# A change to a kernel

A Trainium2 kernel in Tile. Each change is traced through the code before it is run; then its result is given, and at the end why.

## The reference

~~~python
import numpy as np
import jax
import jax.numpy as jnp
def _softmax(x, axis=-1):
    return jax.nn.softmax(x, axis=axis)
def _gelu(x):
    return jax.nn.gelu(x, approximate=True)
def _silu(x):
    return jax.nn.silu(x)
def _sigmoid(x):
    return jax.nn.sigmoid(x)
def _layernorm(x, axis=-1, eps=1e-5):
    m = jnp.mean(x, axis=axis, keepdims=True)
    v = jnp.var(x, axis=axis, keepdims=True)
    return (x - m) / jnp.sqrt(v + eps)
def _scatter_add(tgt, idx, src, axis=0):
    return tgt.at[idx].add(src)
def _segment_sum(src, seg, n):
    return jax.ops.segment_sum(src, seg, n)
kernel_name = 'mk_adj_preln_d1_adj_256_ff77d3'
def setup_inputs(seed: int = 0):
    np.random.seed(seed)
    _w = jnp.asarray
    def _rec_inputs():
        import jax
        import jax.numpy as jnp
        _gk = jax.random.key(seed)
        x = 7.22e-05 + 1 * jax.random.normal(jax.random.fold_in(_gk, 1), (64, 256, 256), jnp.float32)
        _a = jax.random.bernoulli(jax.random.fold_in(_gk, 2), 0.0625, (64, 256, 256))
        _a = jnp.logical_or(_a, jnp.swapaxes(_a, -1, -2))
        _a = jnp.logical_or(_a, jnp.eye(256, dtype=bool))
        _af = _a.astype(jnp.float32)
        adj = _af
        return x, adj
    x, adj = _rec_inputs()
    def _L0_gnn_setup():
        import jax, jax.numpy as jnp
        import numpy as np
        from jax import lax
        DIM = 256
        EPS = 1e-05
        def _bn(h, g, b, m, v):
            scale = g / jnp.sqrt(v + EPS)
            return h * scale[None, :, None] + (b - m * scale)[None, :, None]
        def _conv1d(h, w, pad):
            return lax.conv_general_dilated(h, w, window_strides=(1,), padding=[(pad, pad)], dimension_numbers=('NCH', 'OIH', 'NCH'))
        key = jax.random.key(seed)
        ks = jax.random.split(key, 16)
        bs, n, d = (16, 2048, DIM)
        s = 0.05
        return {'x': jax.random.normal(ks[0], (bs, n, d), jnp.float32), 'mask': jnp.ones((bs, n, n), jnp.float32), 'w_se': jax.random.normal(ks[1], (3, d), jnp.float32) * s, 'b_se': jnp.zeros((3,), jnp.float32), 'conv1_w': jax.random.normal(ks[2], (d, d, 1), jnp.float32) * s, 'bn1_g': jnp.ones((d,), jnp.float32), 'bn1_b': jnp.zeros((d,), jnp.float32), 'bn1_m': jnp.zeros((d,), jnp.float32), 'bn1_v': jnp.ones((d,), jnp.float32), 'conv2_w': jax.random.normal(ks[3], (d, d, 17), jnp.float32) * s, 'bn2_g': jnp.ones((d,), jnp.float32), 'bn2_b': jnp.zeros((d,), jnp.float32), 'bn2_m': jnp.zeros((d,), jnp.float32), 'bn2_v': jnp.ones((d,), jnp.float32), 'w_msg': jax.random.normal(ks[4], (d, d), jnp.float32) * s, 'b_msg': jnp.zeros((d,), jnp.float32), 'w_ih': jax.random.normal(ks[5], (3 * d, 2 * d), jnp.float32) * s, 'b_ih': jnp.zeros((3 * d,), jnp.float32), 'w_hh': jax.random.normal(ks[6], (3 * d, d), jnp.float32) * s, 'b_hh': jnp.zeros((3 * d,), jnp.float32)}
    _L0_gnn_all = _L0_gnn_setup()
    _L0_gnn_in = {k: v for k, v in _L0_gnn_all.items() if k in ('w_se', 'b_se', 'conv1_w', 'bn1_g', 'bn1_b', 'bn1_m', 'bn1_v', 'conv2_w', 'bn2_g', 'bn2_b', 'bn2_m', 'bn2_v', 'w_msg', 'b_msg', 'w_ih', 'b_ih', 'w_hh', 'b_hh', )}
    del _L0_gnn_all
    return {
        "x": x,
        "adj": adj,
        "L0_gnn_w_se": _L0_gnn_in["w_se"],
        "L0_gnn_b_se": _L0_gnn_in["b_se"],
        "L0_gnn_conv1_w": _L0_gnn_in["conv1_w"],
        "L0_gnn_bn1_g": _L0_gnn_in["bn1_g"],
        "L0_gnn_bn1_b": _L0_gnn_in["bn1_b"],
        "L0_gnn_bn1_m": _L0_gnn_in["bn1_m"],
        "L0_gnn_bn1_v": _L0_gnn_in["bn1_v"],
        "L0_gnn_conv2_w": _L0_gnn_in["conv2_w"],
        "L0_gnn_bn2_g": _L0_gnn_in["bn2_g"],
        "L0_gnn_bn2_b": _L0_gnn_in["bn2_b"],
        "L0_gnn_bn2_m": _L0_gnn_in["bn2_m"],
        "L0_gnn_bn2_v": _L0_gnn_in["bn2_v"],
        "L0_gnn_w_msg": _L0_gnn_in["w_msg"],
        "L0_gnn_b_msg": _L0_gnn_in["b_msg"],
        "L0_gnn_w_ih": _L0_gnn_in["w_ih"],
        "L0_gnn_b_ih": _L0_gnn_in["b_ih"],
        "L0_gnn_w_hh": _L0_gnn_in["w_hh"],
        "L0_gnn_b_hh": _L0_gnn_in["b_hh"],
    }
def reference(x, adj, L0_gnn_w_se, L0_gnn_b_se, L0_gnn_conv1_w, L0_gnn_bn1_g, L0_gnn_bn1_b, L0_gnn_bn1_m, L0_gnn_bn1_v, L0_gnn_conv2_w, L0_gnn_bn2_g, L0_gnn_bn2_b, L0_gnn_bn2_m, L0_gnn_bn2_v, L0_gnn_w_msg, L0_gnn_b_msg, L0_gnn_w_ih, L0_gnn_b_ih, L0_gnn_w_hh, L0_gnn_b_hh):
    import jax
    import jax.numpy as jnp
    def _L0_gnn_ref(x, mask, w_se, b_se, conv1_w, bn1_g, bn1_b, bn1_m, bn1_v, conv2_w, bn2_g, bn2_b, bn2_m, bn2_v, w_msg, b_msg, w_ih, b_ih, w_hh, b_hh):
        import jax, jax.numpy as jnp
        import numpy as np
        from jax import lax
        DIM = 256
        EPS = 1e-05
        def _bn(h, g, b, m, v):
            scale = g / jnp.sqrt(v + EPS)
            return h * scale[None, :, None] + (b - m * scale)[None, :, None]
        def _conv1d(h, w, pad):
            return lax.conv_general_dilated(h, w, window_strides=(1,), padding=[(pad, pad)], dimension_numbers=('NCH', 'OIH', 'NCH'))
        d = x.shape[-1]
        xc = jnp.transpose(x, (0, 2, 1))
        h = _bn(_conv1d(xc, conv1_w, 0), bn1_g, bn1_b, bn1_m, bn1_v)
        h = jax.nn.relu(h)
        h = _bn(_conv1d(h, conv2_w, 8), bn2_g, bn2_b, bn2_m, bn2_v)
        x_conv = jnp.transpose(jax.nn.relu(h + xc), (0, 2, 1))
        s = x @ w_se.T + b_se
        sq = jnp.sum(s * s, axis=-1)
        dist = sq[:, :, None] + sq[:, None, :] - 2.0 * jnp.einsum('bnd,bmd->bnm', s, s)
        A = jnp.exp(-dist) * mask
        msg = jax.nn.relu(x @ w_msg.T + b_msg)
        x_nmp = jnp.einsum('bnm,bmd->bnd', A, msg)
        x_in = jnp.concatenate([x_conv, x_nmp], axis=-1)
        gi = x_in @ w_ih.T + b_ih
        gh = x @ w_hh.T + b_hh
        gi_r, gi_z, gi_n = (gi[..., :d], gi[..., d:2 * d], gi[..., 2 * d:])
        gh_r, gh_z, gh_n = (gh[..., :d], gh[..., d:2 * d], gh[..., 2 * d:])
        r = jax.nn.sigmoid(gi_r + gh_r)
        z = jax.nn.sigmoid(gi_z + gh_z)
        nn_ = jnp.tanh(gi_n + r * gh_n)
        return (1.0 - z) * nn_ + z * x
    h = jnp.maximum(_layernorm(x, axis=-1), 0.0)
    x = x + _L0_gnn_ref(h, adj, L0_gnn_w_se, L0_gnn_b_se, L0_gnn_conv1_w, L0_gnn_bn1_g, L0_gnn_bn1_b, L0_gnn_bn1_m, L0_gnn_bn1_v, L0_gnn_conv2_w, L0_gnn_bn2_g, L0_gnn_bn2_b, L0_gnn_bn2_m, L0_gnn_bn2_v, L0_gnn_w_msg, L0_gnn_b_msg, L0_gnn_w_ih, L0_gnn_b_ih, L0_gnn_w_hh, L0_gnn_b_hh)
    return x
~~~

## The kernel

This version passes the check below. Parts that the changes do not touch are left out, as marked.

~~~python
from collections import deque
from contextlib import ExitStack
import cmath
import math
import numpy as np
import concourse.bass as bass
import concourse.tile as tile
from concourse import mybir
from concourse.masks import make_identity
from concourse._compat import with_exitstack
FP = mybir.dt.float32
U16 = mybir.dt.uint16
AF = mybir.ActivationFunctionType
ALU = mybir.AluOpType
LN_EPS = 1e-5
BN_EPS = 1e-5
R2 = math.sqrt(0.5)
C8, T8 = math.cos(math.pi / 8), math.tan(math.pi / 8)
C16, T16 = math.cos(math.pi / 16), math.tan(math.pi / 16)
C5, T5 = math.cos(5 * math.pi / 16), math.tan(5 * math.pi / 16)
class Slots:
    def __init__(self, t, A, n, E):
        self.t = t.rearrange("p (a c n e) -> p a c n e", a=A, c=2, n=n)
    def among(self, a, b):
        s = Slots.__new__(Slots)
        s.t = self.t[:, a:b]
        return s
    def __call__(self, c, s, n=1, step=1):
        if c is None:
            v = self.t.rearrange("p a c n e -> p (a c) n e")
        else:
            v = self.t[:, :, c]
        return v[:, :, s:s + step * (n - 1) + 1:step, :]
class Fft:
    def __init__(self, vector, scalar):
        self.v, self.a = vector, scalar
    def stt(self, out, x, s, y):
        self.v.scalar_tensor_tensor(out, x, s, y, op0=ALU.mult, op1=ALU.add)
    def add(self, out, x, y):
        self.v.tensor_add(out, x, y)
    def sub(self, out, x, y):
        self.v.tensor_sub(out, x, y)
    def scale(self, x, s):
        self.a.mul(x, x, s)
# ... lines 45 to 105 left out
    def branch_back(self, Y, T, h):
        t = T5 if h else T16
        b = h // 2
        d = (lambda c, s, n=1: T(c, s, n))
        q = [self.sub(d(0, 0, 2), Y(0, h, 2), Y(1, h, 2)),
             self.sub(d(0, 2, 2), Y(0, h + 4, 2), Y(1, h + 4, 2)),
             self.add(Y(0, h, 2), Y(0, h, 2), Y(1, h, 2)),
             self.add(Y(0, h + 4, 2), Y(0, h + 4, 2), Y(1, h + 4, 2)),
             self.stt(Y(1, h, 2), d(0, 2, 2), t, d(0, 0, 2)),
             self.stt(Y(1, h + 4, 2), d(0, 0, 2), -t, d(0, 2, 2))]
        q += [self.sub(T(0, 0, 2), Y(0, h, 2, 4), Y(0, h + 1, 2, 4)),
              self.sub(T(1, 0), Y(1, h), Y(1, h + 5)),
              self.add(T(1, 1), Y(1, h + 4), Y(1, h + 1)),
              self.add(Y(0, h, 2, 4), Y(0, h, 2, 4), Y(0, h + 1, 2, 4)),
              self.add(Y(1, h), Y(1, h), Y(1, h + 5)),
              self.sub(Y(1, h + 4), Y(1, h + 4), Y(1, h + 1)),
              self.stt(Y(None, h + 1), T(None, 1), T8, T(None, 0)),
              self.stt(Y(None, h + 5), T(None, 0), -T8, T(None, 1))]
        return q
    def odd_back(self, Y, T):
        q = []
        for c, ro in ((0, 1.0), (1, C5 / C16)):
            q += [self.stt(T(c, 0), Y(c, 2), -ro, Y(c, 0)),
                  self.stt(T(c, 2), Y(c, 6), -ro, Y(c, 4)),
                  self.stt(T(c, 1), Y(c, 7), -ro, Y(c, 1)),
                  self.stt(T(c, 3), Y(c, 3), ro, Y(c, 5)),
                  self.stt(Y(c, 0), Y(c, 2), ro, Y(c, 0)),
                  self.stt(Y(c, 4), Y(c, 6), ro, Y(c, 4)),
                  self.stt(Y(c, 1), Y(c, 7), ro, Y(c, 1)),
                  self.stt(Y(c, 5), Y(c, 3), -ro, Y(c, 5))]
        q += [self.add(Y(None, 2, 2), T(None, 0, 2), T(None, 2, 2)),
              self.sub(Y(None, 6, 2), T(None, 2, 2), T(None, 0, 2))]
        return q
    def odd_factors(self, Y):
        return [self.scale(Y(c, s, 2, 4), f) for c, s, f in (
            (0, 1, C8), (1, 0, C16), (1, 1, C16 * C8), (0, 2, R2), (0, 3, R2 * C8), (1, 2, R2 * C16),
            (1, 3, R2 * C16 * C8))]
# ... lines 143 to 156 left out
    def q_factors(self, Y):
        return [self.scale(Y(c, s, 2, 2), f) for c, s, f in ((0, 1, R2), (1, 0, C8), (1, 1, R2 * C8))]
    def p_back(self, Y, T):
        return [self.sub(T(0, 0), Y(1, 4), Y(0, 4)),
# ... lines 161 to 171 left out
                self.sub(Y(0, 6, 2), T(0, 0, 2), Y(0, 6, 2))]
    def join(self, Yu, Yv, T, part):
        yu, yv, t = (lambda s, v=v: v(None, s, 4).rearrange("p (o g) n e -> p o g (n e)", o=2)[:, :, part]
                     for v in (Yu, Yv, T))
        return [self.add(t(0), yu(4), yu(0)),
                self.sub(yu(4), yu(4), yu(0)),
                self.sub(yv(0), t(0), yv(0)),
                self.sub(yv(4), yu(4), yv(4))]
WIDTH = {FP: 4, U16: 2}
class Task:
    __slots__ = ("engine", "call", "cost", "size", "preds", "succs", "late", "first", "begin", "done", "what")
    def __init__(self, engine, call, cost, size, first):
        self.engine, self.call, self.cost, self.size, self.first = engine, call, cost, size, first
        self.preds, self.succs, self.late = set(), [], math.inf
        import sys as _s
        f=_s._getframe(3)
        self.what='/'.join(str(x) for x in (f.f_code.co_name,f.f_lineno,f.f_back.f_code.co_name,f.f_back.f_lineno,f.f_locals.get('i',f.f_back.f_locals.get('i'))))
class Proxy:
    def __init__(self, rec, name):
        self.rec, self.name = rec, name
    def __getattr__(self, op):
        return lambda *args, **kw: self.rec.record(self.name, op, args, kw)
class Recorder:
    LANES = 8
    TURN = 1.9
    CALM = 20.0
    LAG = {"tensor": 0.25, "vector": 0.14, "scalar": 0.16, "gpsimd": 0.2, "sync": 0.0}
    OWN = {"tensor": 0.0, "vector": 0.12, "scalar": 0.12, "gpsimd": 0.1, "sync": 0.0}
    def __init__(self, nc):
        self.nc, self.tasks, self.live, self.masks = nc, [], {}, {}
        self.first, self.planned, self.dma = None, 0, 2.3
        self.lanes = [deque([0.0] * self.LANES) for _ in range(2)]
        self.free = dict.fromkeys(self.LAG, 0.0)
        self.last, self.behind = {}, None
        for name in ("tensor", "vector", "scalar", "gpsimd", "sync"):
            setattr(self, name, Proxy(self, name))
# ... lines 208 to 236 left out
    def run(self, ap):
        n = WIDTH[ap.dtype]
        for step, count in reversed(list(ap.ap)):
            if step * WIDTH[ap.dtype] != n and count > 1:
                break
            n *= count
        return n
    def share(self, *aps):
        dims = [next((n for _, n in ap.ap if n > 1), 1) for ap in aps]
        return max(k for k in range(1, 17) if all(n % k == 0 for n in dims))
    def access(self, k, ap, write):
# ... lines 248 to 259 left out
        self.live[ap.tensor.name] = keep
    def record(self, engine, op, args, kw):
        method = getattr(getattr(self.nc, engine), op)
        out = kw["out"] if "out" in kw else args[0]
# ... lines 264 to 267 left out
        size = 0
# ... lines 269 to 298 left out
        self.last[engine] = k
# ... lines 300 to 307 left out
    def lag(self, u, v):
        return 0.0 if u.size else (self.OWN if u.engine == v.engine else self.LAG)[u.engine]
    def cost(self, t):
        return 3.2 + t.size if t.size else t.cost
    def plan(self, fixed=False):
        T, new = self.tasks, range(self.planned, len(self.tasks))
        self.planned = len(T)
# ... lines 315 to 330 left out
        def enable(k):
            at = max((T[p].done + self.lag(T[p], T[k]) for p in T[k].preds), default=0.0)
            ready[T[k].engine].append((at, k))
# ... lines 334 to 338 left out
        self.pace = 0.0
        def when(e, at, t):
            now = max(free[e], at)
            if t.size:
                now = max(now, self.lanes[e == "gpsimd"][0])
                if e != "gpsimd" and self.pace + self.CALM < t.late < math.inf:
                    now = max(now, self.dma - 1.0)
            return now
        def commit(k, e, at, now):
            t = T[k]
            ready[e].remove((at, k))
# ... lines 350 to 371 left out
        while len(order) < len(new):
            best = []
            for e in ready:
                cand = [(when(e, at, T[k]), T[k].late, k, at) for at, k in ready[e]]
                if cand:
                    now = min(cand)[0]
                    best.append((now, min(c[1:] for c in cand if c[0] <= now + 1e-9), e))
            now, (_, k, at), e = min(best)
            commit(k, e, at, now)
        return order
    def emit(self, fixed=False):
        for k in self.plan(fixed):
            self.tasks[k].call()
ROOTS = [cmath.exp(1j * math.pi * (f + 8 * h + 16 * c) / 16) for f in (1, 5) for c in (0, 1) for h in (0, 1)]
ROOTS += [cmath.exp(1j * math.pi * (f + 8 * c) / 8) for c in (0, 1) for f in (1, 5)]
ROOTS += [cmath.exp(1j * math.pi * (1 + 4 * c) / 4) for c in (0, 1)] + [1j]
def filter_points(bins, taps):
    cols = []
    for n in bins:
        z = [(ROOTS[n] if n < 15 else 1.0) ** (taps - 1 - t) for t in range(taps)]
        if n < 15:
            cols += [[v.real for v in z], [v.imag - v.real for v in z], [-v.real - v.imag for v in z]]
        else:
            cols += [[1.0] * taps, [(-1.0) ** (taps - 1 - t) for t in range(taps)]]
    return np.array(cols, np.float64).T
@with_exitstack
def kernel_body(
    ctx: ExitStack,
    tc: tile.TileContext,
    x: bass.AP,
    adj: bass.AP,
    se_wT: bass.AP,
    se_b: bass.AP,
# ... lines 405 to 415 left out
):
    nc = Recorder(tc.nc)
    P = 128
    B, N, D = x.shape
    G = 2
    GB = 8
    PB = GB // G
    NB = B // GB
    NP = B // G
    DC = D // P
    MC = N // P
    W = G * N
    TAPS = c2_wT.shape[1]
    SE = se_wT.shape[1]
    KD = 3 * SE
    Q = 32
    L = 16
    NW = N // L
    BINS = 16
    assert DC == 2 and MC == 2 and W == 512 and B % GB == 0 and KD <= Q
    assert TAPS == L + 1 and NW == 16
    const = ctx.enter_context(tc.tile_pool(name="const", bufs=1))
    psum = ctx.enter_context(tc.tile_pool(name="psum", bufs=1, space=bass.MemoryType.PSUM))
    dram = ctx.enter_context(tc.tile_pool(name="dram", bufs=1, space=bass.MemoryType.DRAM))
# ... lines 440 to 442 left out
        def __init__(self, tiles):
            self.tiles, self.n = list(tiles), -1
        def __call__(self):
            self.n += 1
            return self.tiles[self.n % len(self.tiles)]
    def keep(name, *dims):
        return const.tile([P, *dims], FP, name=name)
    SL = GB * DC * L * NW
# ... lines 451 to 459 left out
    w_c1 = keep("w_c1", DC, D)
    w_msg = keep("w_msg", DC, D + SE)
    b_msg = keep("b_msg", D + SE)
    Z = keep("z", 2, G * MC, Q)
    ZT = keep("zT", (1 + MC) * P)
    h1 = keep("h1", G * DC, L, NW + 2)
    x_rows, adj_rows = keep("x", G * MC, D), keep("adj", G * MC, N)
    e_tile, msg_tile = keep("e", G, MC, N), keep("msg", G, MC, D + SE)
    hts = Ring(keep(f"hT{k}", DC, W) for k in range(6))
    st, mv, rstd, shift = (Ring(keep(f"{name}{k}", *dims) for k in range(2)) for name, dims in (
        ("st", (G * MC, 6)), ("mv", (G * MC, 2)), ("rstd", (G * MC,)), ("shift", (G * MC,))))
    SLOTS = 9
    WARM = 35
    slots = [keep(f"wb{k}", DC, D) for k in range(SLOTS)]
    aux = Ring(psum.tile([P, W], FP, name=f"aux{k}") for k in range(4))
    acc = Ring(psum.tile([P, 2, W], FP, name=f"acc{k}") for k in range(2))
    Yvt = keep("Yv", SL)
    Yv = Slots(Yvt, GB * DC, L // 2, NW)
    stage_ctx = ExitStack()
    stage = stage_ctx.enter_context(tc.tile_pool(name="stage", bufs=1))
    adjh = keep("adjh", 2 * MC * W // 2).bitcast(U16).rearrange("p (k w) -> p k w", w=W)
    IN = ("h", "xc", "xn")
    U, V = (Slots(t, GB * DC, L // 2, NW) for t in (Ut, Vt))
    PT, Sv, T = (Slots(t, GB * DC, L // 4, NW) for t in (PTt, Svt, Tt))
    Yu = V
    def rows(t, g):
        return t[g].rearrange("(b h c) d -> h b (c d)", h=L // 2, c=MC)
    def row_tile(t, g):
        return t[:, g * MC:(g + 1) * MC, :].rearrange("p c d -> p (c d)")
    def graph(t, g):
        return t[:, g * N:(g + 1) * N]
    def chunk(t, g, c):
        return t[:, g * N + c * P:g * N + (c + 1) * P]
    SPARE = {k + 1: t[:, SL // 4:] for k, t in enumerate((Tt, Svt, PTt))}
    X, ADJ, HT, XNM, STATS = {}, {}, {}, {}, {}
    def load_rows(t, src, i, eng, rows=rows):
        for g in range(G):
            eng.dma_start(out=row_tile(t, g), in_=rows(src, G * i + g))
    def blocks(t, g):
        return t[g].rearrange("(b h c) d -> b h (c d)", h=L // 2, c=MC)
    def load_x(i, eng=nc.sync):
        if i >= NP:
            return
        X[i] = SPARE[i].rearrange("p (q d) -> p q d", d=D) if i in SPARE else x_rows
        load_rows(X[i], x, i, eng, blocks if i <= PB else rows)
    BY_DMA = 4
    ADJD = {}
    def turn_adj(i):
        if i >= NP:
            return
        nc.sync.dma_start_transpose(out=halves, in_=adj[G * i:G * (i + 1)].rearrange("g n m -> (g n) m").bitcast(U16))
        ADJD[i] = halves_d()
        nc.sync.dma_start(out=ADJD[i].rearrange("k p n -> p k n"), in_=halves)
    def load_adj(i, eng=nc.gpsimd):
        if i >= NP:
            return
        if i < BY_DMA:
            load_rows(adj_rows, adj, i, eng)
            return
        for q in range(2 * MC):
            v = ADJD[i].rearrange("k (a h q) n -> q h (k a) n", a=2 * MC, h=L // 2)
            nc.sync.dma_start(out=adjh[:, q], in_=v[q])
    def join_adj(i):
        if not BY_DMA <= i < NP:
            return
        v = adj_rows.bitcast(U16).rearrange("p (g c) (n j) -> p j c g n", g=G, j=2)
        u = adjh.rearrange("p (c j) (g n) -> p j c g n", j=2, g=G)
        for j in range(2):
            nc.scalar.copy(v[:, j], u[:, j])
    halves_d = Ring(dram.tile([2 * MC, P, W], U16, name=f"halves_d{k}") for k in range(6))
    KG = P // TAPS
    NG = -(-P // KG)
    FULL = NG - 1
    MAIN = KG * TAPS // 16 * 16
    PARTS = [(0, FULL // 6), (FULL // 6, FULL // 3), (FULL // 3, FULL)]
    PASSES = [range(0, 6), range(6, 12), range(12, 16)]
    LAST = P - FULL * KG
    taps = stage.tile([KG * TAPS, NG, DC, D], FP, name="taps")
    evicted = Ring(Yvt[:, k * W:(k + 1) * W] for k in range(8))
    bank_points = [filter_points(p, TAPS) for p in PASSES]
    bank_points.append(filter_points(range(BINS), TAPS))
    points = [stage.tile([P, (KG if n < len(PASSES) else LAST) * f.shape[1]], FP, name=f"points{n}")
              for n, f in enumerate(bank_points)]
    def load_taps(dc, a, b, eng):
        v = c2_wT[dc * P + a * KG:dc * P + b * KG].rearrange("(g k) t o -> (k t) g o", k=KG)
        eng.dma_start(out=taps[:MAIN, a:b, dc, :], in_=v[:MAIN])
    def load_last_taps(dc, eng):
        v = c2_wT[dc * P:dc * P + FULL * KG].rearrange("(g k) t o -> (k t) g o", k=KG)
        eng.dma_start(out=taps[MAIN:KG * TAPS, :FULL, dc, :], in_=v[MAIN:])
    def load_last_group(dc, eng):
        last = c2_wT[dc * P + FULL * KG:(dc + 1) * P]
        eng.dma_start(out=taps[:last.shape[0] * TAPS, FULL, dc, :], in_=last.rearrange("k t o -> (k t) o"))
    def load_points(n, eng):
        f = bank_points[n]
        m = np.zeros((P, KG if n < len(PASSES) else LAST, f.shape[1]), np.float32)
        for k in range(m.shape[1]):
            m[k * TAPS:(k + 1) * TAPS, k] = f
        eng.dma_start(out=points[n], in_=tc.nc.inline_tensor(m.reshape(P, -1), name=f"points{n}").ap())
    ROWS = {}
    def load_vectors(name, srcs, eng):
        n = [v.shape[0] // P for v in srcs]
        t = const.tile([sum(n), P], FP, name=f"{name}_rows")
        for j, v in enumerate(srcs):
            a = sum(n[:j])
            eng.dma_start(out=t[a:a + n[j]], in_=v.rearrange("(k p) -> k p", p=P))
        ROWS[name] = t, n
    nc.first = 0
    nc.gpsimd.memset(e_tile[:, 0], 0.0)
    load_vectors("bn1", bn1, nc.gpsimd)
    load_vectors("bn2", bn2 + [ih_b, hh_b], nc.gpsimd)
    nc.scalar.dma_start(out=w_c1, in_=c1_wT.rearrange("(k p) o -> p k o", p=P))
    load_points(0, nc.scalar)
    for j in range(PB):
        load_x(j)
    for dc in range(DC):
        load_taps(dc, *PARTS[0], nc.sync)
        load_last_taps(dc, nc.sync)
    for n in range(1, len(PASSES) + 1):
        load_points(n, nc.sync)
    for part in PARTS[1:]:
        for dc in range(DC):
            load_taps(dc, *part, nc.sync)
    for dc in range(DC):
        load_last_group(dc, nc.sync)
    nc.first = None
    nc.gpsimd.memset(Z, 0.0)
    nc.gpsimd.memset(Z[:, 0, :, 2 * SE:KD], 1.0)
    nc.gpsimd.memset(Z[:, 1:, :, SE:2 * SE], 1.0)
    nc.gpsimd.memset(h1, 0.0)
    nc.scalar.activation(keep("unused", 1), neg_half[:, :1], AF.Relu)
    mm, transpose = nc.tensor.matmul, (lambda p, v: nc.tensor.transpose(p, v, ident))
    p = aux()
    for _ in range(WARM):
        mm(p[:, :P], e_tile[:, 0, 0, :P], e_tile[:, 0, 0, :P], start=True, stop=True)
    def columns(name):
        t, n = ROWS[name]
        k = sum(n)
        p = aux()
        nc.tensor.transpose(p[:, :k], t, ident[:k, :k])
        c = keep(f"{name}_columns", k)
        nc.vector.tensor_copy(c, p[:, :k])
        return [c[:, sum(n[:j]):sum(n[:j + 1])] for j in range(len(n))]
# ... lines 602 to 608 left out
        nc.behind = None
# ... lines 610 to 618 left out
    BEHIND = {}
    def norm(i):
        stats(i)
        _, m, r, h = STATS[i]
        if i < PB:
            nc.vector.scalar_tensor_tensor(h, m[:, :, 0], -1.0, r, op0=ALU.mult, op1=ALU.mult)
        for j in range(G * MC):
            v = X[i][:, j, :]
            if i == PB or (i == 0 and j < MC):
                nc.vector.tensor_scalar(v, v, m[:, j, 0:1], r[:, j:j + 1], ALU.subtract, ALU.mult)
            else:
                nc.scalar.activation(v, v, AF.Identity, scale=r[:, j:j + 1], bias=h[:, j:j + 1])
        if i == 0:
            BEHIND[1, MC] = nc.last["vector"]
    def fold_bn(params, name, factor=1.0):
        g, b, m, v = params
        scale, shift = keep(f"{name}_scale", DC), keep(f"{name}_shift", DC)
        nc.vector.tensor_scalar(scale, v, BN_EPS, None, ALU.add)
        nc.gpsimd.tensor_tensor(scale, scale, neg_half[:, :DC], ALU.pow)
        nc.vector.tensor_mul(scale, scale, g)
        nc.vector.tensor_mul(shift, m, scale)
        nc.vector.tensor_sub(shift, b, shift)
        if factor != 1.0:
            nc.vector.tensor_scalar(scale, scale, factor, None, ALU.mult)
        return scale, shift
    def transpose_h(i):
        HT[i] = hts()
        for dc in range(DC):
            p = aux()
            for j in range(G * MC):
                transpose(chunk(p, j // MC, j % MC), X[i][:, j, dc * P:(dc + 1) * P])
            t = HT[i][:, dc, :].rearrange("p (q h b) -> p q h b", h=L // 2, b=NW)
            u = p.rearrange("p (q b h) -> p q h b", h=L // 2, b=NW)
            if i == 0 and dc == 0:
                nc.vector.tensor_scalar(t, u, 0.0, None, ALU.max)
            else:
                nc.scalar.activation(t, u, AF.Relu)
    HP = P // 2
    def turn_h(i):
        if i >= NP:
            return
        h = hh.bitcast(FP).rearrange("p k (q d) -> p k q d", d=HP)
        for q in range(G * MC):
            nc.scalar.activation(h[:, :, q], X[i][:, q, :].rearrange("p (k d) -> p k d", d=HP), AF.Relu,
                                 scale=STATS[i][2][:, q:q + 1], bias=STATS[i][3][:, q:q + 1])
        nc.sync.dma_start_transpose(out=halves.rearrange("p k (q n) -> p (k q) n", n=P),
                                    in_=hh.bitcast(FP).rearrange("p k d -> p (k d)").bitcast(U16))
        load_x(i + 1)
    def sort_h(i):
        if i >= NP:
            return
        for j in range(2):
            for k in range(2):
                nc.sync.dma_start(out=hh[k * HP:(k + 1) * HP, j::2, :], in_=halves[j::2, k::2, :])
    def join_h(i):
        if i >= NP:
            return
        HT[i] = hts()
        v = HT[i].bitcast(U16).rearrange("p c (n j) -> p j c n", j=2)
        u = hh.rearrange("p (c j) n -> p j c n", j=2)
        for j in range(2):
            nc.scalar.copy(v[:, j], u[:, j])
    def conv1(i, both=None):
        if i >= NP:
            return
        p = acc() if both else None
        qs = [p[:, o] if both else aux() for o in range(DC)]
        for o, q in enumerate(qs):
            for k in range(DC):
                mm(q, w_c1[:, k, o * P:(o + 1) * P], HT[i][:, k, :], start=(k == 0), stop=(k == DC - 1))
        for o, q in enumerate(qs):
            v = h1.rearrange("p (g o) s b -> p o g s b", o=DC)[:, o, :, :, 1:1 + NW]
            u = q.rearrange("p (g s b) -> p g s b", g=G, b=NW)
            if i == 0 and o == 0:
                nc.vector.tensor_scalar(v, u, s1[:, o:o + 1], h1_shift[:, o:o + 1], ALU.mult, ALU.add)
                nc.vector.tensor_scalar(v, v, 0.0, None, ALU.max)
            else:
                nc.scalar.activation(v, u, AF.Relu, bias=h1_shift[:, o:o + 1], scale=s1[:, o:o + 1])
    def split(i):
        if i >= NP:
            return
        j = i % PB
        hv = h1.rearrange("p a (c h) b -> p (a c) h b", c=2)
        A = slice(2 * G * j * DC, 2 * G * (j + 1) * DC)
        for s, b in ((4, 0), (0, 1)):
            a, bb = hv[:, :, s:s + 4, b:b + NW], hv[:, :, s:s + 4, b + 1:b + 1 + NW]
            fft.sub(V(None, s, 4)[:, A], a, bb)
            fft.add(U(None, s, 4)[:, A], a, bb)
    def forward(k, kinds=(0, 1)):
        a = GB * DC // 2
        u, v, pt, sv, t = (s.among(k * a, (k + 1) * a) for s in (U, V, PT, Sv, T))
        if 0 in kinds:
            fft.odd(v, t, sv)
        if 1 in kinds:
            fft.even(u, pt, t)
    filt = [dram.tile([P, bank_points[n].shape[1], DC, D], FP, name=f"filt{n}") for n in range(len(PASSES))]
    def filters(p, m, g, eng):
        kinds = bank_points[m].shape[1]
        size = min(KG, P - g * KG)
        for dc in range(DC):
            mm(p[:size * kinds, dc * D:(dc + 1) * D], points[m][:size * TAPS, :size * kinds],
               taps[:size * TAPS, g, dc, :], start=dc == 0, stop=True, skip_group_check=True)
        t = taps[:, g].rearrange("p c o -> p (c o)") if m == len(PASSES) - 1 else evicted()
        nc.scalar.copy(t[:size * kinds], p[:size * kinds])
        if m < len(PASSES):
            eng.dma_start(
                out=filt[m][g * KG:g * KG + size].rearrange("k t c o -> (k t) (c o)"), in_=t[:size * kinds])
            return
        for k in range(size):
            for n, f in enumerate(filt):
                a = k * kinds + 3 * PASSES[n][0]
                nc.sync.dma_start(out=f[g * KG + k].rearrange("t c o -> t (c o)"), in_=t[a:a + f.shape[1]])
    free = deque(range(SLOTS))
    WB = deque()
    TURNS = []
    for m in range(0, BINS // 2, 2):
        TURNS += [(n, 0) for n in range(2 * m, 2 * m + 4)]
        for n in range(2 * m, 2 * m + 4, 2):
            TURNS += [(k, kind) for kind in (1, 2) for k in (n, n + 1) if (k, kind) != (BINS - 1, 2)]
    pending = deque()
    def load_kinds(count=SLOTS):
        for _ in range(count):
            if not (free and pending):
                return
            n, kind = pending.popleft()
            WB.append((free.popleft(), n, kind))
            m = n // len(PASSES[0])
            nc.sync.dma_start(out=slots[WB[-1][0]], in_=filt[m][:, 3 * (n - PASSES[m][0]) + kind])
    def operands(n):
        if n < 8:
            c, h = n // 2 % 2, n // 4 * 2 + n % 2
            return Sv(c, h), V(c, 4 + h), V(c, h)
        if n < 12:
            c, h = (n - 8) // 2, n % 2
            return U(c, 4 + h), U(c, h), U(c, 2 + h)
        if n < 14:
            return U(n - 12, 6), PT(n - 12, 2), PT(n - 12, 3)
        if n == 14:
            return U(0, 7), PT(0, 1), PT(1, 1)
        return U(1, 7), PT(1, 0), None
    OPEN = {}
    def product(p, n, kind, start):
        k, a, b = WB.popleft()
        assert (a, b) == (n, kind)
        for o in range(DC):
            for c in range(DC):
                mm(p[:, (n % 2 * DC + o) * P:(n % 2 * DC + o + 1) * P], slots[k][:, c, o * P:(o + 1) * P],
                   operands(n)[kind][:, c::DC, 0, :], start=start and not (o or c), stop=c == DC - 1,
                   skip_group_check=True)
        free.append(k)
        load_kinds(2)
    def begin(m):
        p = OPEN[m] = acc()
        for n in (2 * m, 2 * m + 1):
            product(p[:, 0], n, 0, n % 2 == 0)
        nc.scalar.copy(p[:, 1], p[:, 0])
    def complete(m):
        p = OPEN.pop(m)
        for kind in (1, 2):
            for n in (2 * m, 2 * m + 1):
                if operands(n)[kind] is not None:
                    product(p[:, 2 - kind], n, kind, False)
        re, im = (p[:, c].rearrange("p (n a e) -> p a n e", n=2, e=NW) for c in range(2))
        if m < 4:
            nc.scalar.copy(Yv(m % 2, m // 2 * 2, 2), re)
            nc.scalar.copy(Yv(m % 2, 4 + m // 2 * 2, 2), im)
        elif m < 6:
            nc.scalar.copy(Yu(m - 4, 0, 2), re)
            nc.scalar.copy(Yu(m - 4, 2, 2), im)
        elif m == 6:
            t = Yu.t[:, :, :, 6:8, :].rearrange("p a c n e -> p n a c e")
            nc.scalar.copy(t[:, 0], re)
            nc.scalar.copy(t[:, 1], im)
        else:
            nc.scalar.copy(Yu(0, 5)[:, :, 0], re[:, :, 0])
            nc.scalar.copy(Yu(1, 5)[:, :, 0], im[:, :, 0])
            nc.scalar.copy(Yu(1, 4)[:, :, 0], re[:, :, 1])
            nc.scalar.mul(Yu(0, 4)[:, :, 0], im[:, :, 1], 0.5)
    def xcv(j, o):
        return Yvt[:, (o * GB + G * j) * N:(o * GB + G * (j + 1)) * N]
    def join(i):
        j = i % PB
        fft.join(Yu, Yv, T, slice(2 * G * j, 2 * G * (j + 1)))
        for o in range(DC):
            v = xcv(j, o)
            nc.vector.scalar_tensor_tensor(v, v, s2[:, o:o + 1], HT[i][:, o, :], op0=ALU.mult, op1=ALU.add)
            nc.scalar.activation(v, v, AF.Relu, bias=h2_shift[:, o:o + 1])
# ... lines 806 to 822 left out
    def embed(i):
        if i >= NP:
            return
        p = aux()
        for j in range(2):
            transpose(p[:, j * P:(j + 1) * P], Z[:, j].rearrange("p q s -> p (q s)"))
        nc.scalar.copy(ZT[:, :P], p[:, :P])
        for q in range(G * MC):
            for c in range(MC):
                m = q // MC * MC + c
                nc.scalar.copy(ZT[q * Q:(q + 1) * Q, (1 + c) * P:(2 + c) * P], p[m * Q:(m + 1) * Q, P:2 * P])
    def affinity(i):
        if i >= NP:
            return
        for g in range(G):
            for c in range(MC):
                q = g * MC + c
                p = aux()
                rows_q = slice(q * Q, q * Q + KD)
                mm(p[:, :N], ZT[rows_q, :P], ZT[rows_q, P:], start=True, stop=True)
                nc.scalar.activation(e_tile[:, g, c], p[:, :N], AF.Exp, scale=-1.0)
        for g in range(G):
            for c in range(MC):
                e = e_tile[:, g, c].rearrange("p (c h b) -> p c h b", c=MC, b=NW)
                nc.vector.tensor_mul(e, e, adj_rows[:, g * MC + c].rearrange("p (b h c) -> p c h b", c=MC, b=NW))
        if i < BY_DMA:
            at = adjh.bitcast(FP).rearrange("p a n -> p (a n)").rearrange("p (g c n) -> p g c n", g=G, c=MC)
            for g in range(G):
                q = aux()
                for c in range(MC):
                    for r in range(MC):
                        transpose(q[:, c * N + r * P:c * N + (r + 1) * P], e_tile[:, g, r, c * P:(c + 1) * P])
                nc.scalar.copy(at[:, g].rearrange("p c n -> p (c n)"), q)
        if i + 1 < BY_DMA:
            load_adj(i + 1)
    def aggregate(i):
        if i >= NP:
            return
        XNM[i] = xnms()
        at = e_tile
        if i < BY_DMA:
            at = adjh.bitcast(FP).rearrange("p a n -> p (a n)").rearrange("p (g c n) -> p g c n", g=G, c=MC)
        for dc in range(DC):
            p = aux()
            for g in range(G):
                for c in range(MC):
                    mm(graph(p, g), msg_tile[:, g, c, dc * P:(dc + 1) * P], at[:, g, c, :],
                       start=(c == 0), stop=(c == MC - 1))
            nc.scalar.activation(XNM[i][:, dc, :], p, AF.Copy)
    SUM, ROLE = {}, {}
    def block(i, name, c, g):
        if name == "h":
            return HT[i][:, c, g * N:(g + 1) * N]
        if name == "xn":
            return XNM[i][:, c, g * N:(g + 1) * N]
        o = (c * GB + G * (i % PB) + g) * N
        return Yvt[:, o:o + N]
    def roles():
        if len(free) == SLOTS:
            ROLE.clear()
            for r in ("ah", "axn", "axc", "bh", "bxn", "bxc", "e", "tz0", "tz1"):
                ROLE[r] = free.popleft()
    def give(*names):
        for r in names:
            free.append(ROLE.pop(r))
    def two(t):
        return t.rearrange("p c d -> p (c d)").rearrange("p (j n) -> p j n", n=N)
    def corners(i, name):
        if name == "xc":
            v = Yvt.rearrange("p (q n) -> p q n", n=N)
            q = G * (i % PB)
            return v[:, q:q + GB + 2:GB + 1], v[:, q + 1:q + 2]
        v = (HT if name == "h" else XNM)[i].rearrange("p c (g n) -> p (c g) n", n=N)
        return v[:, 0:4:3], v[:, 1:2]
    def sums(i, name):
        t = SUM[i, name] = [two(slots[ROLE[r + name]]) for r in "ab"]
        v, w = corners(i, name)
        nc.vector.tensor_add(t[0], v, w.to_broadcast([P, 2, N]))
        for k, u in ((0, block(i, name, 1, 1)), (1, block(i, name, 1, 0))):
            nc.vector.tensor_add(t[1][:, k], t[0][:, 0] if k == 0 else t[1][:, 0], u)
    def weight(gate, name, c, m):
        w, k = (w_hh, c) if name == "h" else (w_ih, (DC if name == "xn" else 0) + c)
        return w[:, k, gate * D + m * P:gate * D + (m + 1) * P]
    def extra(gate, name, n):
        return w_x[:, n, IN.index(name), gate]
# ... lines 908 to 922 left out
    RZ = ((0, 0, ("h", "xn", "xc")), (1, 1, ("h", "xn", "xc")))
    NH = ((0, 2, ("xn", "xc")), (1, 2, ("h",)))
    def part(p, k, i, unit, start=False):
        terms = [(half, gate, name) for name in ("h", "xn", "xc") for half, gate, names in unit if name in names]
        for n, (half, gate, name) in enumerate(terms):
            w, v = factors(k, i, gate, name)
            mm(p[:, half * N:(half + 1) * N], w, v, start=start and n == 0, stop=n >= len(terms) - 2,
               skip_group_check=True)
    def weight_sums():
        for names, v in ((slice(0, 1), w_hh.rearrange("p (s c) f -> p s c f", c=DC)),
                         (slice(1, 3), w_ih.rearrange("p (s c) f -> p s c f", c=DC))):
            def at(c, m):
                return v[:, :, c].rearrange("p s (y f) -> p s y f", y=3)[:, :, :, m * P:(m + 1) * P]
            x = [w_x[:, n, names] for n in range(3)]
            fft.sub(x[0], at(0, 1), at(1, 1))
            fft.sub(x[1], at(0, 1), at(0, 0))
            fft.sub(at(0, 1), at(0, 0), x[0])
            fft.add(x[2], at(1, 0), x[1])
            fft.sub(x[2], x[2], at(1, 1))
            nc.vector.tensor_scalar(at(1, 1), at(1, 1), -1.0, None, ALU.mult)
    def seven(i, unit, opened):
        A = acc()
        part(A[:, 0], 1, i, unit, True)
        E = acc()
# ... lines 947 to 960 left out
    def halfs(p, k):
        return p[:, :, k * N:(k + 1) * N]
    def pieces(t):
        return t.rearrange("p (g n) -> p g n", n=N)
    def gates(i, between=None):
        tr, gn = tr_tile, gn_tile
        tz = [slots[ROLE[f"tz{dc}"]].rearrange("p c d -> p (c d)") for dc in range(DC)]
        def rz(dc, p):
            for gate, t in ((0, tr[:, dc]), (1, tz[dc])):
                nc.scalar.activation(pieces(t), halfs(p, gate), AF.Tanh,
                                     bias=b_rz[:, gate * DC + dc:gate * DC + dc + 1], scale=0.5 - dc)
        def n(dc, p):
# ... lines 973 to 984 left out
            for j in range(2):
                nc.scalar.copy(back.bitcast(U16).rearrange("p (c j n) -> p c j n", c=DC, j=2)[:, dc, j], u[:, j])
        def last(dc, g, p):
            a = slice(g * N, (g + 1) * N)
            v, d = gn[:, dc, a], tr[:, dc, a]
# ... lines 990 to 1037 left out
    def deliver(i):
        y = back.rearrange("p (q d) -> p q d", d=D)
        t = gn_tile.rearrange("p c n -> p (c n)").bitcast(U16)
        v = y.bitcast(U16).rearrange("p q (c d j) -> p j c q d", c=DC, j=2)
        u = t.rearrange("p (c j q d) -> p j c q d", j=2, c=DC, d=P)
        for j in range(2):
            nc.scalar.copy(v[:, j], u[:, j])
        for g in range(G):
            nc.gpsimd.dma_start(out=row_tile(y, g), in_=rows(x, G * i + g), accum_op=ALU.add)
            nc.gpsimd.dma_start(out=rows(out, G * i + g), in_=row_tile(y, g))
    FIRST = PARTS[1][1]
    steps = deque((m, g) for g in range(FIRST) for m in range(len(PASSES)))
    steps.extend((0, g) for g in range(FIRST, FULL))
    steps.append((len(PASSES), FULL))
    steps.extend((m, g) for m in range(1, len(PASSES)) for g in range(FIRST, FULL))
    banks = [0]
    def filter_steps(n, wide=True):
        for _ in range(n):
            banks[0] += 1
            p = acc()[:, 0] if wide and banks[0] % 3 == 0 else aux()
            filters(p, *steps.popleft(), nc.gpsimd if len(steps) % 2 else nc.sync)
    norm(0)
    bn1 = columns("bn1")
    s1, h1_shift = fold_bn(bn1, "bn1")
    for j in range(PB):
        if j > 0:
            norm(j)
        transpose_h(j)
        conv1(j, True)
        split(j)
        filter_steps((1, 2, 3, 3)[j])
    *bn2, b_ih, b_hh = columns("bn2")
    s2, h2_shift = fold_bn(bn2, "bn2", 1.0 / L)
    b_rz = keep("b_rz", 2 * DC)
    nc.vector.tensor_add(b_rz, b_ih[:, :2 * DC], b_hh[:, :2 * DC])
    nc.vector.tensor_scalar(b_rz, b_rz, 0.5, None, ALU.mult)
    nc.gpsimd.dma_start(out=w_msg[:, :, D:], in_=se_wT.rearrange("(k p) s -> p k s", p=P))
    for t, v in ((b_msg[:, :D], msg_b), (b_msg[:, D:], se_b)):
        nc.gpsimd.dma_start(out=t, in_=bass.AP(tensor=v.tensor, offset=v.offset, ap=[[0, P], [1, v.shape[0]]]))
    nc.sync.dma_start(out=w_msg[:, :, :D], in_=msg_wT.rearrange("(k p) o -> p k o", p=P))
    load_adj(0, nc.sync)
    load_x(PB)
    for kind in (0, 1):
        for k in range(2):
            forward(k, (kind,))
    THIRD = FULL - FIRST
    filter_steps(len(steps) - THIRD - 8)
    pending.extend(TURNS)
    load_kinds()
    message(0)
    filter_steps(8)
    for b in range(NB):
        i = b * PB
        nxt = i + PB
        if b > 0:
            finish(i - 1)
        begin(0)
        begin(1)
        complete(0)
        embed(i)
        complete(1)
        fft.branch_back(Yv, T, 0)
        if b == 0:
            filter_steps(THIRD // 3, False)
        begin(2)
        affinity(i)
        if b > 0:
            load_adj(i + 1)
            give("tz0", "tz1")
        begin(3)
        if b == 0:
            filter_steps(THIRD // 3, False)
        complete(2)
        complete(3)
        if b == 0:
            filter_steps(len(steps), False)
            norm(nxt)
        fft.branch_back(Yv, T, 2)
        fft.odd_back(Yv, T)
        if b == 0:
            nc.emit()
            stage_ctx.close()
            late = ctx.enter_context(tc.tile_pool(name="late", bufs=1, reuse_waits="tile"))
            w_x = late.tile([P, 3, len(IN), 3, P], FP, name="w_x")
            xnms = Ring(late.tile([P, DC, W], FP, name=f"xnm{k}") for k in range(2))
            gn_tile, tr_tile = (late.tile([P, DC, W], FP, name=n) for n in ("gn", "tr"))
            back = late.tile([P, DC * W], FP, name="back")
            hh, halves = (late.tile([P, 2 * MC, W], U16, name=n) for n in ("hh", "halves"))
# ... lines 1126 to 1181 left out
        def between():
            affinity(i + 2)
            join_h(nxt + 1)
            stats(nxt + 2)
# ... lines 1186 to 1197 left out
        def between():
            join_h(nxt + 2)
            join_adj(i + 3)
            message(i + 3)
            stats(nxt + 3)
# ... lines 1203 to 1212 left out
        def between():
            affinity(i + 3)
            join_h(nxt + 3)
            conv1(nxt + 3)
            split(nxt + 3)
            if b + 1 < NB:
                forward(1)
            stats(nxt + 4)
# ... lines 1221 to 1233 left out
        def between():
            join_adj(nxt)
# ... lines 1236 to 1243 left out
def kernel(**inputs):
# ... lines 1245 to 1250 left out
    x, adj = _np.asarray(inputs["x"]), _np.asarray(inputs["adj"])
# ... lines 1252 to 1270 left out
    for name, v in layout.items():
        v = _np.ascontiguousarray(v)
        arrays[f"in_{name}_dram"] = v
        a[name] = nc.dram_tensor(f"in_{name}_dram", v.shape, _mybir.dt.from_np(v.dtype), kind="ExternalInput").ap()
    out = nc.dram_tensor("out_0_dram", x.shape, _mybir.dt.from_np(_np.dtype("float32")), kind="ExternalOutput").ap()
# ... lines 1276 to 1283 left out
~~~

## The check

Each version is built for the chip and then run in the instruction-level simulator with its race detector on. The run must end, and the outputs must be finite and agree with the reference within bounds. A version can fail by a data race, a semaphore race, a deadlock, NaN or inf, wrong values, a read of memory that it has not written, or a refusal by the build. The simulator fills memory that was never written with NaN and refuses most reads of bytes that still belong to an earlier tile. Tile gives a tile its slot at its first write; tiles of one tag take their slots in the order in which the code first writes them, while other ready work may be reordered; a deadlock over slots is found when the kernel is built.

## Change 1, to the kernel above

~~~diff
--- before.py
+++ after.py
@@ -179,13 +179,10 @@
                 self.sub(yv(4), yu(4), yv(4))]
 WIDTH = {FP: 4, U16: 2}
 class Task:
-    __slots__ = ("engine", "call", "cost", "size", "preds", "succs", "late", "first", "begin", "done", "what")
+    __slots__ = ("engine", "call", "cost", "size", "preds", "succs", "late", "first", "begin", "done")
     def __init__(self, engine, call, cost, size, first):
         self.engine, self.call, self.cost, self.size, self.first = engine, call, cost, size, first
         self.preds, self.succs, self.late = set(), [], math.inf
-        import sys as _s
-        f=_s._getframe(3)
-        self.what='/'.join(str(x) for x in (f.f_code.co_name,f.f_lineno,f.f_back.f_code.co_name,f.f_back.f_lineno,f.f_locals.get('i',f.f_back.f_locals.get('i'))))
 class Proxy:
     def __init__(self, rec, name):
         self.rec, self.name = rec, name
@@ -385,14 +382,14 @@
 ROOTS = [cmath.exp(1j * math.pi * (f + 8 * h + 16 * c) / 16) for f in (1, 5) for c in (0, 1) for h in (0, 1)]
 ROOTS += [cmath.exp(1j * math.pi * (f + 8 * c) / 8) for c in (0, 1) for f in (1, 5)]
 ROOTS += [cmath.exp(1j * math.pi * (1 + 4 * c) / 4) for c in (0, 1)] + [1j]
-def filter_points(bins, taps):
+def filter_points(kinds, taps):
     cols = []
-    for n in bins:
-        z = [(ROOTS[n] if n < 15 else 1.0) ** (taps - 1 - t) for t in range(taps)]
+    for n, kind in kinds:
         if n < 15:
-            cols += [[v.real for v in z], [v.imag - v.real for v in z], [-v.real - v.imag for v in z]]
+            z = [ROOTS[n] ** (taps - 1 - t) for t in range(taps)]
+            cols.append([(v.real, v.imag - v.real, -v.real - v.imag)[kind] for v in z])
         else:
-            cols += [[1.0] * taps, [(-1.0) ** (taps - 1 - t) for t in range(taps)]]
+            cols.append([(1.0 - 2.0 * kind) ** (taps - 1 - t) for t in range(taps)])
     return np.array(cols, np.float64).T
 @with_exitstack
 def kernel_body(
@@ -469,7 +466,7 @@
     st, mv, rstd, shift = (Ring(keep(f"{name}{k}", *dims) for k in range(2)) for name, dims in (
         ("st", (G * MC, 6)), ("mv", (G * MC, 2)), ("rstd", (G * MC,)), ("shift", (G * MC,))))
     SLOTS = 9
-    WARM = 35
+    WARM = 21
     slots = [keep(f"wb{k}", DC, D) for k in range(SLOTS)]
     aux = Ring(psum.tile([P, W], FP, name=f"aux{k}") for k in range(4))
     acc = Ring(psum.tile([P, 2, W], FP, name=f"acc{k}") for k in range(2))
@@ -514,7 +511,7 @@
         if i >= NP:
             return
         if i < BY_DMA:
-            load_rows(adj_rows, adj, i, eng)
+            load_rows(adj_rows, adj, i, eng, blocks)
             return
         for q in range(2 * MC):
             v = ADJD[i].rearrange("k (a h q) n -> q h (k a) n", a=2 * MC, h=L // 2)
@@ -532,12 +529,18 @@
     FULL = NG - 1
     MAIN = KG * TAPS // 16 * 16
     PARTS = [(0, FULL // 6), (FULL // 6, FULL // 3), (FULL // 3, FULL)]
-    PASSES = [range(0, 6), range(6, 12), range(12, 16)]
+    TURNS = []
+    for m in range(0, BINS // 2, 2):
+        TURNS += [(n, 0) for n in range(2 * m, 2 * m + 4)]
+        for n in range(2 * m, 2 * m + 4, 2):
+            TURNS += [(k, kind) for kind in (1, 2) for k in (n, n + 1) if (k, kind) != (BINS - 1, 2)]
+    PASSES = [TURNS[a:a + 16] for a in range(0, len(TURNS), 16)]
+    PLACE = {t: (m, k) for m, p in enumerate(PASSES) for k, t in enumerate(p)}
     LAST = P - FULL * KG
     taps = stage.tile([KG * TAPS, NG, DC, D], FP, name="taps")
     evicted = Ring(Yvt[:, k * W:(k + 1) * W] for k in range(8))
     bank_points = [filter_points(p, TAPS) for p in PASSES]
-    bank_points.append(filter_points(range(BINS), TAPS))
+    bank_points.append(filter_points(TURNS, TAPS))
     points = [stage.tile([P, (KG if n < len(PASSES) else LAST) * f.shape[1]], FP, name=f"points{n}")
               for n, f in enumerate(bank_points)]
     def load_taps(dc, a, b, eng):
@@ -565,9 +568,8 @@
         ROWS[name] = t, n
     nc.first = 0
     nc.gpsimd.memset(e_tile[:, 0], 0.0)
+    nc.scalar.dma_start(out=w_c1, in_=c1_wT.rearrange("(k p) o -> p k o", p=P))
     load_vectors("bn1", bn1, nc.gpsimd)
-    load_vectors("bn2", bn2 + [ih_b, hh_b], nc.gpsimd)
-    nc.scalar.dma_start(out=w_c1, in_=c1_wT.rearrange("(k p) o -> p k o", p=P))
     load_points(0, nc.scalar)
     for j in range(PB):
         load_x(j)
@@ -582,10 +584,6 @@
     for dc in range(DC):
         load_last_group(dc, nc.sync)
     nc.first = None
-    nc.gpsimd.memset(Z, 0.0)
-    nc.gpsimd.memset(Z[:, 0, :, 2 * SE:KD], 1.0)
-    nc.gpsimd.memset(Z[:, 1:, :, SE:2 * SE], 1.0)
-    nc.gpsimd.memset(h1, 0.0)
     nc.scalar.activation(keep("unused", 1), neg_half[:, :1], AF.Relu)
     mm, transpose = nc.tensor.matmul, (lambda p, v: nc.tensor.transpose(p, v, ident))
     p = aux()
@@ -678,6 +676,7 @@
         u = hh.rearrange("p (c j) n -> p j c n", j=2)
         for j in range(2):
             nc.scalar.copy(v[:, j], u[:, j])
+    S1 = []
     def conv1(i, both=None):
         if i >= NP:
             return
@@ -686,6 +685,12 @@
         for o, q in enumerate(qs):
             for k in range(DC):
                 mm(q, w_c1[:, k, o * P:(o + 1) * P], HT[i][:, k, :], start=(k == 0), stop=(k == DC - 1))
+            if i == o == 0:
+                nc.behind = nc.last["tensor"]
+                bn1 = columns("bn1")
+                nc.behind = None
+                S1.extend(fold_bn(bn1, "bn1"))
+        s1, h1_shift = S1
         for o, q in enumerate(qs):
             v = h1.rearrange("p (g o) s b -> p o g s b", o=DC)[:, o, :, :, 1:1 + NW]
             u = q.rearrange("p (g s b) -> p g s b", g=G, b=NW)
@@ -726,15 +731,10 @@
             return
         for k in range(size):
             for n, f in enumerate(filt):
-                a = k * kinds + 3 * PASSES[n][0]
+                a = k * kinds + n * len(PASSES[0])
                 nc.sync.dma_start(out=f[g * KG + k].rearrange("t c o -> t (c o)"), in_=t[a:a + f.shape[1]])
     free = deque(range(SLOTS))
     WB = deque()
-    TURNS = []
-    for m in range(0, BINS // 2, 2):
-        TURNS += [(n, 0) for n in range(2 * m, 2 * m + 4)]
-        for n in range(2 * m, 2 * m + 4, 2):
-            TURNS += [(k, kind) for kind in (1, 2) for k in (n, n + 1) if (k, kind) != (BINS - 1, 2)]
     pending = deque()
     def load_kinds(count=SLOTS):
         for _ in range(count):
@@ -742,8 +742,8 @@
                 return
             n, kind = pending.popleft()
             WB.append((free.popleft(), n, kind))
-            m = n // len(PASSES[0])
-            nc.sync.dma_start(out=slots[WB[-1][0]], in_=filt[m][:, 3 * (n - PASSES[m][0]) + kind])
+            m, k = PLACE[n, kind]
+            nc.sync.dma_start(out=slots[WB[-1][0]], in_=filt[m][:, k])
     def operands(n):
         if n < 8:
             c, h = n // 2 % 2, n // 4 * 2 + n % 2
@@ -826,7 +826,10 @@
         p = aux()
         for j in range(2):
             transpose(p[:, j * P:(j + 1) * P], Z[:, j].rearrange("p q s -> p (q s)"))
-        nc.scalar.copy(ZT[:, :P], p[:, :P])
+        if i < BY_DMA:
+            nc.scalar.copy(ZT[:, :P].rearrange("p (b h) -> p h b", b=NW), p[:, :P].rearrange("p (h b) -> p h b", b=NW))
+        else:
+            nc.scalar.copy(ZT[:, :P], p[:, :P])
         for q in range(G * MC):
             for c in range(MC):
                 m = q // MC * MC + c
@@ -852,7 +855,8 @@
                 for c in range(MC):
                     for r in range(MC):
                         transpose(q[:, c * N + r * P:c * N + (r + 1) * P], e_tile[:, g, r, c * P:(c + 1) * P])
-                nc.scalar.copy(at[:, g].rearrange("p c n -> p (c n)"), q)
+                nc.scalar.copy(at[:, g].rearrange("p c (r h b) -> p (c r) h b", r=MC, b=NW),
+                               q.rearrange("p (k b h) -> p k h b", k=MC * MC, b=NW))
         if i + 1 < BY_DMA:
             load_adj(i + 1)
     def aggregate(i):
@@ -1057,8 +1061,13 @@
             p = acc()[:, 0] if wide and banks[0] % 3 == 0 else aux()
             filters(p, *steps.popleft(), nc.gpsimd if len(steps) % 2 else nc.sync)
     norm(0)
-    bn1 = columns("bn1")
-    s1, h1_shift = fold_bn(bn1, "bn1")
+    power = nc.behind = nc.last["gpsimd"]
+    nc.gpsimd.memset(h1, 0.0)
+    nc.gpsimd.memset(Z, 0.0)
+    nc.gpsimd.memset(Z[:, 0, :, 2 * SE:KD], 1.0)
+    nc.gpsimd.memset(Z[:, 1:, :, SE:2 * SE], 1.0)
+    load_vectors("bn2", bn2 + [ih_b, hh_b], nc.gpsimd)
+    nc.behind = None
     for j in range(PB):
         if j > 0:
             norm(j)
@@ -1071,9 +1080,11 @@
     b_rz = keep("b_rz", 2 * DC)
     nc.vector.tensor_add(b_rz, b_ih[:, :2 * DC], b_hh[:, :2 * DC])
     nc.vector.tensor_scalar(b_rz, b_rz, 0.5, None, ALU.mult)
+    nc.behind = power
     nc.gpsimd.dma_start(out=w_msg[:, :, D:], in_=se_wT.rearrange("(k p) s -> p k s", p=P))
     for t, v in ((b_msg[:, :D], msg_b), (b_msg[:, D:], se_b)):
         nc.gpsimd.dma_start(out=t, in_=bass.AP(tensor=v.tensor, offset=v.offset, ap=[[0, P], [1, v.shape[0]]]))
+    nc.behind = None
     nc.sync.dma_start(out=w_msg[:, :, :D], in_=msg_wT.rearrange("(k p) o -> p k o", p=P))
     load_adj(0, nc.sync)
     load_x(PB)
@@ -1098,7 +1109,7 @@
         complete(1)
         fft.branch_back(Yv, T, 0)
         if b == 0:
-            filter_steps(THIRD // 3, False)
+            filter_steps(THIRD // 2, False)
         begin(2)
         affinity(i)
         if b > 0:
@@ -1106,11 +1117,10 @@
             give("tz0", "tz1")
         begin(3)
         if b == 0:
-            filter_steps(THIRD // 3, False)
+            filter_steps(len(steps), False)
         complete(2)
         complete(3)
         if b == 0:
-            filter_steps(len(steps), False)
             norm(nxt)
         fft.branch_back(Yv, T, 2)
         fft.odd_back(Yv, T)
~~~

### Trace

**Step 1. Hunks in order.**
- `Task`: drops the `what` slot and its frame lookup.
- `filter_points`: takes `(n, kind)` pairs, one column each.
- `WARM`: 35 to 21 warm-up matmuls on `e_tile[:, 0, 0]` into one aux tile.
- `load_adj`: for `i < BY_DMA`, layout `blocks` in `adj_rows`.
- `TURNS` moves up; `PASSES` becomes slices of 16 pairs; `PLACE` is new; the last bank of points uses `TURNS`.
- Loads: `w_c1` goes before bn1; the bn2 load and the memsets of `Z` and `h1` move after `norm(0)`, with `nc.behind` set.
- `conv1`: bn1 columns and `fold_bn` are recorded inside, once; results in `S1`.
- `filters`, `load_kinds`: new row offset `n * len(PASSES[0])`, new index `PLACE`.
- `embed`, `affinity`: permuted copies for `i < BY_DMA`.
- Main loop: filter steps are now 6, then all the rest before `complete(2)`.

**Step 2. Are the filter columns still right?** `TURNS` has 12 pairs for each of four values of m, less `(15, 2)`: 47. `PASSES` has lengths 16, 16, 15. For n < 15 the tuple `(v.real, v.imag - v.real, -v.real - v.imag)[kind]` gives the old three columns. For n = 15, `1.0 - 2.0 * kind` is 1 or -1, the old two columns. `ROOTS` has 8 + 4 + 3 = 15 entries, and n = 15 never indexes it. Closed by `if n < 15`.

**Step 3. Do the filter matmuls fit?** KG = 128 // 17 = 7, NG = 19, FULL = 18, LAST = 2. Points widths are 7·16 = 112, 112, 7·15 = 105 and 2·47 = 94; the sum is 423. The old widths were 126, 126, 77, 94, also 423, so stage space does not grow. Output partitions are 112, 105 or 94, all at most 128. `taps` has 119 partitions, so the in-place eviction of pass 2, `t[:105]`, fits. Both dc halves go to one bank: start on dc = 0 clears the bits, and dc = 1 finds clear bits in its own columns and overwrites, the rule on the Trainium skill's PSUM page.

**Step 4. Does the last group land in the right rows?** `a = k * kinds + n * len(PASSES[0])` with kinds = 47: for k = 0 the starts are 0, 16, 32 with lengths 16, 16, 15, ending at 47; for k = 1 they are 47, 63, 79, ending at 94. `bank_points.append(filter_points(TURNS, TAPS))` is in the same order as the concatenated passes. A load of `(n, kind)` reads `filt[m][:, k]` with `m, k = PLACE[n, kind]`, matching the written `t` axis. Right rows.

**Step 5. Could a load of `filt[2]` be recorded before its writes?** This is the main risk of re-cutting the passes. There are 55 steps: 18 for g < 6, 12 of pass 0, 1 of the last group, 12 of pass 1, 12 of pass 2. The first loop runs 1 + 2 + 3 + 3 = 9, leaving 46. `filter_steps(len(steps) - THIRD - 8)` runs 26, so 35 are done: pass 0 and the last group are complete, and pass 1 has 4 of its 12. The first `load_kinds()` takes turns 0 to 8, all pass 0. After `filter_steps(8)` pass 1 is whole.

Each product frees one slot, so the newest loaded turn is 8 plus the products done. After `complete(1)` there are 12 products, newest turn 20, in pass 1. After `begin(3)`, 16 products and turn 24. The 24th product, the last of `complete(3)`, loads turn 32, the first of pass 2. With the old place of the last filter steps, after `complete(3)`, that load would precede the writes. The diff moves `filter_steps(len(steps), False)` ahead of `complete(2)`, and 6 + 6 = 12 finishes the pass. Closed by that line.

**Step 6. Do late filter steps overwrite live Yv data?** `evicted` aliases `Yvt`, and `complete(0)` writes `Yv`. The 12 steps left then are all m = 2, which evict to `taps[:, g]`, not to `evicted()`. Each g's pass 2 is its last use of `taps`. `wide=False` takes aux banks only, so the two open acc tiles of `begin(2)` and `begin(3)` are untouched. No overwrite.

**Step 7. Row order of the affinity.** `blocks` puts node b·16 + h·2 + c at partition b·8 + h. HT columns are (q h b), so the `Z` transposes deliver (h b) columns; the body of `message` is left out, but the old `rows` layout, (h b), agrees with that. The new copy writes `ZT[:, :P].rearrange("p (b h) -> p h b", b=NW)` from `p (h b) -> p h b`: element (h, b) goes to b·8 + h, both shapes [128, 8, 16]. As the stationary operand it makes rows of `e_tile` (b h), the row order of `adj_rows`. Columns come from `ZT[:, P:]`, still (c h b), and the mask view `p (b h c) -> p c h b` is unchanged. The product is element-aligned.

**Step 8. Is the order restored before `aggregate`?** The transposes put e's columns on partitions (h b) and its rows at c·256 + r·128 + b·8 + h of `q`. The copy reads `p (k b h) -> p k h b` with k = 4 and writes `p c (r h b) -> p (c r) h b`; c has stride 256 and r 128, so they merge into one axis, and both sides are [128, 4, 8, 16]. `at` gets its columns in (r h b), as `XNM` needs, and its partitions in (h b), as `msg_tile` has. It is a ScalarE read of fp32 PSUM within one bank, legal. For i ≥ 4 neither side changes: `load_adj` takes the `ADJD` branch and `embed` takes the plain copy. The two conditions are the same `BY_DMA`.

**Step 9. Moved memsets and loads.** `h1` is zeroed after `norm(0)` and before `conv1(0)`, whose reads and the border reads in `split(0)` come later. `Z` is zeroed before `message(0)`, and its ones follow the zero in record order. `ROWS["bn2"]` is filled before `columns("bn2")`. The name `bn2` is still the parameter list there, since `*bn2, ...` comes later. `power` is an earlier task index, because `nc.last["gpsimd"]` exists from the `e_tile` memset on. How `record` uses `behind` is left out; as an extra predecessor it points only backward, so it makes no cycle.

**Step 10. bn1 inside `conv1`.** For i = 0, o = 0 the columns transpose goes into an `aux()` tile while the convolution uses `acc()`, so the banks differ. `if i == o == 0` runs once, and `S1.extend` gets exactly two values before `s1, h1_shift = S1`. Later calls unpack the same list. The local `bn1` shadows nothing that `conv1` reads. `nc.behind` returns to None before `fold_bn`.

**Step 11. Remaining hunks.** Fewer warm-up matmuls touch only a throwaway aux tile, whose source is memset. Any use of `what` in left-out lines cannot be seen; none is printed.

**Step 12. Forecast.** No fault was found. The riskiest new access is the load of turn 32 from `filt[2]` at the end of `complete(3)`, closed by the `filter_steps(len(steps), False)` moved before `complete(2)`. Next is the row permutation, closed by the paired copies of steps 7 and 8. The forecast is that the version passes.

Verdict before the run: it passes the check (chance of passing: 88 in 100).

### Result

The version passed the check. It also gave the right result on a Trainium2 chip.

## Why change 1 passed

A near version produced NaN or inf:

~~~text
NonfiniteError: filt2_137 has 14336 nan elements, 21.875%
~~~

From that version to this one (the hunks that bear on the fault; 7 others are left out):

~~~diff
--- before.py
+++ after.py
@@ -1103,5 +1110,5 @@
         fft.branch_back(Yv, T, 0)
         if b == 0:
-            filter_steps(THIRD // 3, False)
+            filter_steps(THIRD // 2, False)
         begin(2)
         affinity(i)
@@ -1111,9 +1118,8 @@
         begin(3)
         if b == 0:
-            filter_steps(THIRD // 3, False)
+            filter_steps(len(steps), False)
         complete(2)
         complete(3)
         if b == 0:
-            filter_steps(len(steps), False)
             norm(nxt)
         fft.branch_back(Yv, T, 2)
~~~

The tightest place is the load of the first turn of pass 2. In `load_kinds`, `filt[m][:, k]` is read as soon as a slot frees, and its `filters` writes must be recorded before that read.

`load_kinds()` first takes turns 0 to 8, and each product then loads one more. `complete(3)` ends with the 24th product, which loads turn 32, `PLACE` (2, 0).

With THIRD = 12, this version runs `filter_steps(THIRD // 2, False)`, 6 steps, then `filter_steps(len(steps), False)` before `complete(2)`. All twelve late steps are therefore recorded first.

The near version ran `THIRD // 3` twice, 8 steps, and left 4 until after `complete(3)`. One column of `filt[2]` is 128·2·256 = 65536 elements. Four missing groups of KG = 7 channels make 28 rows of 512, which is 14336, or 21.875%. The message prints exactly these numbers, on `filt2_137`. The read saw DRAM that those four groups had not written, and the simulator fills such memory with NaN.

The rule comes from the code's record order, with the check's NaN fill. The kernel before the change left its last filter steps after `complete(3)` safely, because its `PASSES` went by bins: turn 32 is (10, 1), which lay in pass 1, and bin 12 first came at turn 36.

The trace in hindsight. The forecast was right. Step 5 decided it: 55 steps, 12 left for pass 2, turn 32 loaded by the 24th product, and the moved `filter_steps(len(steps), False)`; each count holds on recounting, and the near run confirms its remark on the old placement. 

Step 7 and step 8 rested on the left-out `message` for the row order of `Z` and `msg_tile`. Step 9 rested on the left-out `record` for `behind`, and step 11 could not see left-out uses of `what`. The pass, in the simulator and on the chip, settles these doubts for this version.

To carry over. When a change regroups which producer pass makes each item, recount at which consumer step the first item of the last pass is loaded, and check that every producer step of that pass is recorded before it.
